# A change to a kernel

A Trainium2 kernel in Tile for eight cores. Each change is traced through the code before it is run; then its result is given, and at the end why.

## The inputs

From the reference program:

~~~python
kernel_name = 'mk_prb_d1_jaxref_r8_6bbae1'
~~~

The reference program's inputs, by name, type and shape, before any split over the cores:

~~~text
L0_attn_x: bfloat16 [32, 256, 128]
L0_attn_Wq: bfloat16 [128, 128]
L0_attn_Wk: bfloat16 [128, 128]
L0_attn_Wv: bfloat16 [128, 128]
L0_attn_Wo: bfloat16 [128, 128]
L0_ffn_ln1_w: bfloat16 [128]
L0_ffn_ln1_b: bfloat16 [128]
L0_ffn_in_proj_w: bfloat16 [384, 128]
L0_ffn_in_proj_b: bfloat16 [384]
L0_ffn_out_proj_w: bfloat16 [128, 128]
L0_ffn_out_proj_b: bfloat16 [128]
L0_ffn_ln2_w: bfloat16 [128]
L0_ffn_ln2_b: bfloat16 [128]
L0_ffn_router_w: bfloat16 [8, 128]
L0_ffn_w1: bfloat16 [8, 128, 256]
L0_ffn_w2: bfloat16 [8, 256, 128]
~~~

## The kernel

This version passes the check below.

~~~python
import ml_dtypes
import numpy as np
import concourse.bass as bass
import concourse.tile as tile
from concourse import mybir
BF = mybir.dt.bfloat16
F32 = mybir.dt.float32
I32 = mybir.dt.int32
ALU = mybir.AluOpType
ACTF = mybir.ActivationFunctionType
AX = mybir.AxisListType
EPS = 1e-5
SH_A = 40.0
SH_B = 32.0
NEG = -30000.0
LIM = 1e32
def input_shard_spec():
    return {}
def _const_table():
    row = np.arange(128)
    ident = np.eye(128, dtype=np.float32)
    pc = ident - 1.0 / 128
    t = row % 32
    s = np.arange(512) % 32
    maskb = np.where(s[None, :] >= t[:, None], 0.0, NEG).astype(np.float32)
    own = (row[:, None] // 32 == np.arange(4)[None, :]).astype(np.float32)
    feat = own * (row[:, None] % 32 < 10)
    m4 = ((row[:, None] % 32) // 8 == np.arange(4)[None, :]).astype(np.float32)
    return np.concatenate([ident, pc, feat, own, m4, maskb], axis=1).astype(ml_dtypes.bfloat16)
def kernel(tc: tile.TileContext, ins: dict, outs: list) -> None:
    nc = tc.nc
    out = outs[0]
    x = ins["L0_attn_x"]
    cbf_d = nc.inline_tensor(_const_table(), name="cbf")
    a_loc = nc.dram_tensor("a_loc", [4, 256, 128], BF, kind="Internal")
    a_all = nc.dram_tensor("a_all", [8, 4, 32, 128], BF, kind="Internal")
    with (
        tc.sbuf_pool(name="cst", bufs=1) as cp,
        tc.sbuf_pool(name="wk", bufs=2) as wp,
        tc.psum_pool(name="ps", bufs=2) as pp,
    ):
        def psm(shape, dt, name):
            return pp.tile(shape, dt, name=name, tag="m", bufs=3)
        def pss(shape, dt, name):
            return pp.tile(shape, dt, name=name, tag="s", bufs=2)
        def psa(shape, dt, name):
            return pp.tile(shape, dt, name=name, tag="a", bufs=1)
        cbf = cp.tile([128, 780], BF, name="cbft")
        wraw = cp.tile([128, 384], BF, name="wraw")
        xa = cp.tile([128, 4, 2, 128], BF, name="xa")
        xb = cp.tile([128, 8, 128], BF, name="xb")
        nc.scalar.dma_start(out=cbf[:, 0:268], in_=cbf_d[:, 0:268])
        pid_s = nc.sync.partition_id()
        nc.gpsimd.dma_start(out=wraw[:, 256:384], in_=ins["L0_attn_Wv"][:, :])
        nc.scalar.dma_start(out=wraw[:, 0:128], in_=ins["L0_attn_Wq"][:, :])
        nc.scalar.dma_start(out=wraw[:, 128:256], in_=ins["L0_attn_Wk"][:, :])
        nc.sync.dma_start(
            out=xa[:, 0, :, :], in_=x[bass.ds(pid_s * 4, 1), :, :].rearrange("o (p c) f -> p (o c) f", c=2))
        nc.sync.dma_start(
            out=xa[:, 1:4, :, :], in_=x[bass.ds(pid_s * 4 + 1, 3), :, :].rearrange("o (p c) f -> p o c f", c=2))
        for j in range(4):
            nc.sync.dma_start(out=xb[32 * j:32 * j + 32, :, :], in_=x[:, bass.ds(pid_s * 32 + j * 8, 8), :])
        ident = cbf[:, 0:128]
        pcen = cbf[:, 128:256]
        selm = cbf[:, 256:264]
        m4 = cbf[:, 264:268]
        maskb = cbf[:, 268:780]
        ipw = cp.tile([128, 3, 128], BF, name="ipw")
        opw = cp.tile([128, 128], BF, name="opw")
        wo = cp.tile([128, 128], BF, name="wo")
        w1 = cp.tile([128, 8, 256], BF, name="w1")
        w2 = cp.tile([128, 16, 128], BF, name="w2")
        vrow = cp.tile([7, 128], BF, name="vrow")
        orow = cp.tile([1, 128], BF, name="orow")
        rw = cp.tile([8, 128], BF, name="rw")
        nc.sync.dma_start(out=ipw[:], in_=ins["L0_ffn_in_proj_w"][:, :].rearrange("(c o) h -> o c h", o=128))
        for i, n in enumerate(("ln1_w", "ln1_b", "ln2_w", "ln2_b")):
            nc.sync.dma_start(out=vrow[i:i + 1, :], in_=ins["L0_ffn_" + n][:].unsqueeze(0))
        nc.sync.dma_start(out=vrow[4:7, :], in_=ins["L0_ffn_in_proj_b"][:].rearrange("(c o) -> c o", o=128))
        nc.sync.dma_start(out=opw[:], in_=ins["L0_ffn_out_proj_w"][:, :])
        nc.sync.dma_start(out=orow[:], in_=ins["L0_ffn_out_proj_b"][:].unsqueeze(0))
        nc.sync.dma_start(out=rw[:], in_=ins["L0_ffn_router_w"][:, :])
        nc.sync.dma_start(out=cbf[:, 268:780], in_=cbf_d[:, 268:780])
        nc.sync.dma_start(out=wo[:], in_=ins["L0_attn_Wo"][:, :])
        for q in range(2):
            nc.sync.dma_start(out=w1[:, 4 * q:4 * q + 4, :], in_=ins["L0_ffn_w1"][4 * q:4 * q + 4, :, :].rearrange("e h f -> h e f"))
        for q in range(2):
            nc.sync.dma_start(
                out=w2[:, 8 * q:8 * q + 8, :],
                in_=ins["L0_ffn_w2"][4 * q:4 * q + 4, :, :].rearrange("e (k f) h -> f (e k) h", f=128),
            )
        tok = cp.tile([128, 4, 2, 48, 32], BF, name="tok")
        onesb = cp.tile([128, 128], BF, name="onesb")
        onesf = cp.tile([128, 1], F32, name="onesf")
        nc.vector.memzero(tok[:, 0, 0, 0:32, :])
        nc.vector.memzero(tok[:, 0, 1, 0:32, :])
        nc.vector.memset(onesb[:], 1.0)
        nc.vector.memset(onesf[:], 1.0)
        vb = cp.tile([128, 8, 16, 9], BF, name="vb")
        for b in range(4):
            if b:
                nc.gpsimd.memzero(tok[:, b, 0, 0:32, :])
                nc.gpsimd.memzero(tok[:, b, 1, 0:32, :])
            for c in range(2):
                nc.gpsimd.memset(tok[:, b, c, 16:32, 10:12], 1.0)
                nc.gpsimd.memset(tok[:, b, c, 32:48, 8:9], 1.0)
        nc.gpsimd.memset(vb[:, :, :, 8:9], 1.0)
        def rsqrt(dst, v, n, name):
            t = cp.tile([128, n], F32, name=name + "t")
            y = cp.tile([128, n], F32, name=name + "y")
            ops = [
                lambda: nc.vector.tensor_scalar(out=t[:].bitcast(I32), in0=v.bitcast(I32), scalar1=1, scalar2=None, op0=ALU.arith_shift_right),
                lambda: nc.vector.tensor_scalar(out=y[:].bitcast(I32), in0=t[:].bitcast(I32), scalar1=-1, scalar2=0x5F375A86, op0=ALU.mult, op1=ALU.add),
            ]
            for it in range(3):
                o = dst if it == 2 else y[:]
                ops += [
                    lambda: nc.vector.scalar_tensor_tensor(out=t[:], in0=y[:], scalar=-0.5, in1=y[:], op0=ALU.mult, op1=ALU.mult),
                    lambda: nc.vector.tensor_tensor(out=t[:], in0=t[:], in1=v, op=ALU.mult),
                    lambda o=o: nc.vector.scalar_tensor_tensor(out=o, in0=t[:], scalar=1.5, in1=y[:], op0=ALU.add, op1=ALU.mult),
                ]
            return ops
        def il(*lists):
            lists = [list(x) for x in lists]
            n = max(len(x) for x in lists)
            done = [0] * len(lists)
            for k in range(1, n + 1):
                for m, x in enumerate(lists):
                    while done[m] < len(x) * k // n:
                        x[done[m]]()
                        done[m] += 1
        sta = cp.tile([128, 8, 6], F32, name="sta")
        mva = cp.tile([128, 8, 2], F32, name="mva")
        va = cp.tile([128, 24], F32, name="va")
        ra = cp.tile([128, 24], F32, name="ra")
        def a_stats(i):
            return [lambda: nc.vector.bn_stats(out=sta[:, i, :], in_=xa[:, i // 2, i % 2, :]),
                    lambda: nc.vector.bn_aggr(out=mva[:, i, :], in_=sta[:, i, :])]
        PE, ACT, DVE = mybir.EngineType.PE, mybir.EngineType.Activation, mybir.EngineType.DVE
        startup = tc.manual_schedule(engines={PE, ACT, DVE})
        startup.__enter__()
        il(a_stats(0), a_stats(1))
        nc.vector.tensor_scalar(out=va[:, 0:2], in0=mva[:, 0:2, 1], scalar1=EPS, scalar2=None, op0=ALU.add)
        wps = psm([128, 384], F32, "wps")
        nc.tensor.matmul(wps[:], lhsT=pcen, rhs=wraw[:], start=True, stop=True)
        wsum = cp.tile([128, 32], F32, name="wsum")
        wv32 = wps[:, 0:256].rearrange("p (h d) -> p h d", d=8)
        wcc = cp.tile([128, 32, 8], F32, name="wcc")
        whi = cp.tile([128, 384], BF, name="whi")
        wlo = cp.tile([128, 256], BF, name="wlo")
        wccf = wcc[:].rearrange("p h d -> p (h d)")
        il([lambda: nc.vector.tensor_reduce(out=wsum[:], in_=wv32, axis=AX.X, op=ALU.add),
            lambda: nc.vector.scalar_tensor_tensor(out=wcc[:], in0=wsum[:].unsqueeze(2).to_broadcast([128, 32, 8]), scalar=-0.125,
                                                   in1=wv32, op0=ALU.mult, op1=ALU.add),
            lambda: nc.vector.tensor_copy(out=whi[:, 0:256], in_=wccf),
            lambda: nc.vector.tensor_tensor(out=wlo[:], in0=wccf, in1=whi[:, 0:256], op=ALU.subtract)],
           rsqrt(ra[:, 0:2], va[:, 0:2], 2, "r0"))
        xta = cp.tile([128, 8, 128], BF, name="xta")
        def a_xt(lo, n):
            tp = psm([128, n, 128], BF, "tpa")
            for i in range(n):
                nc.tensor.transpose(tp[:, i, :], xa[:, (lo + i) // 2, (lo + i) % 2, :], ident)
            nc.scalar.copy(out=xta[:, lo:lo + n, :], in_=tp[:])
        a_xt(0, 2)
        nc.scalar.copy(out=whi[:, 256:384], in_=wps[:, 256:384])
        a_xt(2, 4)
        a_xt(6, 2)
        sumb = cp.tile([128, 2, 8], F32, name="sumb")
        mvb = cp.tile([128, 2, 8], F32, name="mvb")
        msq = cp.tile([128, 8], F32, name="msq")
        junk = cp.tile([128, 128], F32, name="junk")
        xln = cp.tile([128, 8, 128], BF, name="xln")
        xnb = cp.tile([128, 8, 128], F32, name="xnb")
        def b_stats(i):
            nc.scalar.activation(out=junk[:], in_=xb[:, i, :], func=ACTF.Identity, accum_out=sumb[:, 0, i:i + 1])
            nc.scalar.activation(out=junk[:], in_=xb[:, i, :], func=ACTF.Square, accum_out=sumb[:, 1, i:i + 1])
        def norms():
            vv = mvb[:, 1, :]
            return [
                lambda: nc.vector.tensor_scalar(out=mvb[:, 0, :], in0=sumb[:, 0, :], scalar1=1.0 / 128, scalar2=None, op0=ALU.mult),
                lambda: nc.vector.tensor_tensor(out=msq[:], in0=mvb[:, 0, :], in1=mvb[:, 0, :], op=ALU.mult),
                lambda: nc.vector.scalar_tensor_tensor(out=vv, in0=sumb[:, 1, :], scalar=1.0 / 128, in1=msq[:], op0=ALU.mult, op1=ALU.subtract),
                lambda: nc.vector.tensor_scalar(out=va[:, 8:16], in0=vv, scalar1=EPS, scalar2=None, op0=ALU.add),
                lambda: nc.vector.tensor_scalar(out=va[:, 16:24], in0=vv, scalar1=1.0 + EPS, scalar2=EPS * EPS, op0=ALU.mult, op1=ALU.add),
            ] + rsqrt(ra[:, 8:24], va[:, 8:24], 16, "r2")
        def b_xln():
            return [lambda i=i: nc.vector.tensor_scalar(out=xln[:, i, :], in0=xb[:, i, :], scalar1=mvb[:, 0, i:i + 1],
                                                        scalar2=ra[:, 16 + i:17 + i], op0=ALU.subtract, op1=ALU.mult) for i in range(8)]
        def b_xnb(obias):
            for i in range(8):
                nc.gpsimd.tensor_scalar(out=xnb[:, i, :], in0=xb[:, i, :], scalar1=mvb[:, 0, i:i + 1], scalar2=ra[:, 8 + i:9 + i],
                                        op0=ALU.subtract, op1=ALU.mult)
            nc.gpsimd.tensor_tensor(out=xnb[:], in0=xnb[:], in1=obias[:].unsqueeze(1).to_broadcast([128, 8, 128]), op=ALU.add)
        c7 = 1.0 / 7
        sq7 = cp.tile([128, 4, 2, 32], F32, name="sq7")
        sqs = {}
        act_next = []
        def flush_act():
            while act_next:
                act_next.pop(0)()
        def dummy(n, cols=384, alloc=None):
            if n:
                dm = (alloc or psm)([128, 512], F32, "dm")
                for _ in range(n):
                    nc.tensor.matmul(dm[:, 0:cols], lhsT=ident, rhs=wraw[:, 0:cols], start=True, stop=True)
        def a_qkv(b, c):
            if c == 0:
                sqs[b] = wp.tile([128, 2, 256], F32, name="sq")
            sq = sqs[b]
            i = 2 * b + c
            qp = psm([128, 384], F32, "qp")
            nc.tensor.matmul(qp[:], lhsT=xta[:, i, :], rhs=whi[:], start=True, stop=False)
            nc.tensor.matmul(qp[:, 0:256], lhsT=xta[:, i, :], rhs=wlo[:], start=False, stop=True)
            act_next.append(lambda: nc.scalar.activation(out=sq[:, c, :], in_=qp[:, 0:256], func=ACTF.Square, scale=ra[:, i:i + 1]))
            return [lambda: nc.vector.tensor_scalar(
                out=tok[:, b, c, :, 0:8], in0=qp[:].rearrange("p (h d) -> p h d", d=8),
                scalar1=ra[:, i:i + 1], scalar2=None, op0=ALU.mult,
            )]
        def a_var(b):
            sq = sqs[b]
            s7 = sq7[:, b, :, :]
            return [
                lambda: nc.vector.tensor_reduce(out=s7.rearrange("p c h -> p (c h)"), in_=sq[:].rearrange("p c (h d) -> p (c h) d", d=8), axis=AX.X, op=ALU.add),
                lambda: nc.vector.tensor_scalar(out=tok[:, b, :, 16:32, 8], in0=s7[:, :, 16:32], scalar1=c7, scalar2=1e-30, op0=ALU.mult, op1=ALU.add),
                lambda: nc.vector.scalar_tensor_tensor(
                    out=tok[:, b, :, 16:32, 9], in0=s7[:, :, 16:32], scalar=c7, in1=tok[:, b, :, 16:32, 8],
                    op0=ALU.mult, op1=ALU.subtract),
                lambda: nc.vector.tensor_scalar(
                    out=tok[:, b, :, 0:16, 8:10], in0=s7[:, :, 0:16].unsqueeze(3).to_broadcast([128, 2, 16, 2]),
                    scalar1=c7, scalar2=None, op0=ALU.mult),
            ]
        mus = cp.tile([128, 4, 4], F32, name="mus")
        def a_mu1(b):
            s7 = sq7[:, b, :, :]
            kvs = psm([128, 16], F32, "kvs")
            for c in range(2):
                nc.tensor.matmul(kvs[:], lhsT=onesb[:], rhs=tok[:, b, c, 16:32, 8], start=(c == 0), stop=(c == 1))
            u = wp.tile([128, 2, 16], F32, name="u")
            w = wp.tile([128, 2, 16], BF, name="w")
            rk = wp.tile([128, 16], F32, name="rk")
            ws[b] = w
            ops = [
                lambda: nc.vector.reciprocal(out=rk[:], in_=kvs[:]),
                lambda: nc.vector.scalar_tensor_tensor(out=u[:], in0=s7[:, :, 16:32], scalar=256.0 / 28.0,
                                                       in1=rk[:].unsqueeze(1).to_broadcast([128, 2, 16]), op0=ALU.mult, op1=ALU.mult),
                lambda: nc.vector.tensor_scalar(out=u[:], in0=u[:], scalar1=10.0, scalar2=0.1, op0=ALU.min, op1=ALU.max),
            ]
            for p in range(5):
                ops.append(lambda p=p: nc.vector.tensor_tensor(out=w[:] if p == 4 else u[:], in0=u[:], in1=u[:], op=ALU.mult))
            return ops
        def a_mu2(b):
            w = ws[b]
            mup = psm([128, 32], F32, "mup")
            for g in range(4):
                for c in range(2):
                    nc.tensor.matmul(
                        mup[:, g * 4:g * 4 + 4],
                        lhsT=tok[:, b, c, 16 + 4 * g:20 + 4 * g, :].rearrange("p h d -> p (h d)"),
                        rhs=w[:, c, 4 * g:4 * g + 4], start=(c == 0), stop=(c == 1))
            for c in range(2):
                nc.tensor.matmul(mup[:, 16:32], lhsT=onesb[:], rhs=w[:, c, :], start=(c == 0), stop=(c == 1))
            mum = wp.tile([128, 2, 4, 4], F32, name="mum")
            mur = wp.tile([128, 2, 4], F32, name="mur")
            mub = wp.tile([128, 4], BF, name="mub")
            return [
                lambda: nc.vector.tensor_tensor(
                    out=mum[:], in0=mup[:].rearrange("p (a g h) -> p a g h", a=2, g=4),
                    in1=selm.rearrange("p (a h) -> p a h", a=2).unsqueeze(2).to_broadcast([128, 2, 4, 4]), op=ALU.mult),
                lambda: nc.vector.tensor_reduce(out=mur[:], in_=mum[:], axis=AX.X, op=ALU.add),
                lambda: nc.vector.reciprocal(out=mur[:, 1, :], in_=mur[:, 1, :]),
                lambda: nc.vector.tensor_tensor(out=mub[:], in0=mur[:, 0, :], in1=mur[:, 1, :], op=ALU.mult),
                lambda: nc.vector.tensor_copy(out=mus[:, b, :], in_=mub[:]),
            ]
        def a_kt(src, mu, fast=False):
            kt = wp.tile([128, 4, 256], BF, name="kt")
            ktp = psm([128, 4, 256], BF, "ktp")
            for g in range(4):
                for c in range(2):
                    nc.tensor.transpose(ktp[:, g, c * 128:(c + 1) * 128],
                                        src[:, c, 16 + 4 * g:20 + 4 * g, :].rearrange("p h d -> p (h d)"), ident)
            for g in range(4):
                nc.vector.tensor_scalar(out=kt[:, g, :], in0=ktp[:, g, :], scalar1=mu[:, g:g + 1],
                                        scalar2=None, op0=ALU.subtract)
            return kt
        def a_qt(src, eng=None):
            qt = wp.tile([128, 4, 256], BF, name="qt")
            qtp = psm([128, 4, 256], BF, "qtp")
            for g in range(4):
                for c in range(2):
                    nc.tensor.transpose(qtp[:, g, c * 128:(c + 1) * 128],
                                        src[:, c, 4 * g:4 * g + 4, :].rearrange("p h d -> p (h d)"), ident)
            if eng is nc.scalar:
                nc.scalar.copy(out=qt[:], in_=qtp[:])
            else:
                nc.vector.tensor_copy(out=qt[:], in_=qtp[:])
            return qt
        def a_sc(qt, kt, g, hp, banks):
            for c in range(2):
                for hh in range(2):
                    r0 = 32 * (2 * hp + hh)
                    nc.tensor.matmul(
                        banks[hh][:, c * 256:(c + 1) * 256],
                        lhsT=kt[r0:r0 + 12, g, c * 128:(c + 1) * 128],
                        rhs=qt[r0:r0 + 12, g, :], start=True, stop=True)
        def a_ex(sp, shift):
            pt = wp.tile([128, 2, 512], BF, name="pt", bufs=4)
            nc.scalar.activation(out=pt[:], in_=sp[:], func=ACTF.Exp, scale=0.125, bias=-shift)
            return pt
        def a_av(av, pt, src, g, hp):
            for hh in range(2):
                h = 4 * g + 2 * hp + hh
                for cs in range(2):
                    for c in range(2):
                        nc.tensor.matmul(
                            av[:, cs, h, :],
                            lhsT=pt[:, hh, c * 256 + cs * 128:c * 256 + cs * 128 + 128],
                            rhs=src[:, c, 32 + h, 0:9], start=(c == 0), stop=(c == 1))
        chka = cp.tile([128, 4, 2, 16], F32, name="chka")
        chkb = cp.tile([128, 4, 4, 8], F32, name="chkb")
        def a_norm(av, rc):
            nc.vector.reciprocal(out=rc, in_=av[:, :, :, 8])
            ao = wp.tile([128, 2, 16, 8], BF, name="ao")
            nc.vector.tensor_tensor(out=ao[:], in0=av[:, :, :, 0:8], in1=rc.unsqueeze(3).to_broadcast([128, 2, 16, 8]), op=ALU.mult)
            return ao
        def a_tr(ao):
            aop = psm([128, 2, 128], BF, "aop")
            for c in range(2):
                nc.tensor.transpose(aop[:, c, :], ao[:, c, :, :].rearrange("p h d -> p (h d)"), ident)
            aot = wp.tile([128, 2, 128], BF, name="aot")
            nc.vector.tensor_copy(out=aot[:], in_=aop[:])
            return aot
        def a_wo(aot, dst):
            yp = psm([128, 2, 128], F32, "yp")
            for c in range(2):
                nc.tensor.matmul(yp[:, c, :], lhsT=aot[:, c, :], rhs=wo[:], start=True, stop=True)
            ya = wp.tile([128, 2, 128], BF, name="ya")
            nc.vector.tensor_copy(out=ya[:], in_=yp[:])
            nc.sync.dma_start(out=dst, in_=ya[:])
        def count_safe(rc, name):
            n = rc.shape[1]
            cm = cp.tile([128, n], F32, name=name + "cm")
            nc.vector.tensor_scalar(out=cm[:], in0=rc, scalar1=1.0 / LIM, scalar2=None, op0=ALU.is_ge)
            nc.vector.scalar_tensor_tensor(out=cm[:], in0=rc, scalar=LIM, in1=cm[:], op0=ALU.is_le, op1=ALU.mult)
            cs = cp.tile([128, 1], F32, name=name + "cs")
            nc.vector.tensor_reduce(out=cs[:], in_=cm[:], axis=AX.X, op=ALU.add)
            return cs
        def flag_matmul(css):
            cps = psm([1, 1], F32, "cps")
            for k, cs in enumerate(css):
                nc.tensor.matmul(cps[:], lhsT=cs[:], rhs=onesf[:], start=(k == 0), stop=(k == len(css) - 1))
            fl = cp.tile([1, 1], I32, name="fl")
            nc.vector.tensor_scalar(out=fl[:], in0=cps[:], scalar1=2.0 * 128.0 * 128.0, scalar2=None, op0=ALU.not_equal)
            return fl
        def read_flag(fl):
            return nc.values_load(fl[0:1, 0:1], min_val=0, max_val=1)
        def a_exact():
            with tc.For_i(0, 4, 1) as bi:
                src = wp.tile([128, 2, 48, 32], BF, name="srcx", bufs=1)
                tokb = tok[:, bass.ds(bi, 1), :, :, :].rearrange("p o c h d -> p (o c) h d")
                nc.vector.tensor_copy(out=src[:, :, 0:32, :], in_=tokb[:, :, 0:32, :])
                nc.vector.tensor_copy(out=src[:, :, 32:48, 0:9], in_=tokb[:, :, 32:48, 0:9])
                mux = wp.tile([128, 4], F32, name="mux", bufs=1)
                nc.vector.tensor_copy(out=mux[:], in_=mus[:, bass.ds(bi, 1), :].rearrange("p o g -> p (o g)"))
                kt = a_kt(src, mux)
                qt = a_qt(src)
                nm = wp.tile([128, 2, 16], F32, name="nm", bufs=1)
                for g in range(4):
                    for hp in range(2):
                        sp = [psm([128, 2, 256], F32, "spx") for _ in range(2)]
                        for cs in range(2):
                            for hh in range(2):
                                r0 = 32 * (2 * hp + hh)
                                nc.tensor.matmul(sp[hh][:, cs, :], lhsT=qt[r0:r0 + 12, g, cs * 128:(cs + 1) * 128],
                                                 rhs=kt[r0:r0 + 12, g, :], start=True, stop=True)
                        for hh in range(2):
                            nc.vector.tensor_reduce(out=nm[:, :, 4 * g + 2 * hp + hh], in_=sp[hh][:], axis=AX.X, op=ALU.max)
                nmt = wp.tile([128, 2, 16, 32], BF, name="nmt", bufs=1)
                nc.vector.memzero(nmt[:])
                nc.vector.tensor_scalar(out=nmt[:, :, :, 10], in0=nm[:], scalar1=-1.0, scalar2=None, op0=ALU.mult)
                nc.vector.scalar_tensor_tensor(out=nmt[:, :, :, 11], in0=nm[:], scalar=-1.0, in1=nmt[:, :, :, 10],
                                               op0=ALU.mult, op1=ALU.subtract)
                nmp = psm([128, 4, 256], BF, "nmp")
                for g in range(4):
                    for c in range(2):
                        nc.tensor.transpose(nmp[:, g, c * 128:(c + 1) * 128],
                                            nmt[:, c, 4 * g:4 * g + 4, :].rearrange("p h d -> p (h d)"), ident)
                qt2 = wp.tile([128, 4, 256], BF, name="qt2", bufs=1)
                nc.vector.tensor_tensor(out=qt2[:], in0=nmp[:], in1=qt[:], op=ALU.add)
                av = psa([128, 2, 16, 9], F32, "avx")
                for g in range(4):
                    for hp in range(2):
                        sp = [psm([128, 512], F32, "spy") for _ in range(2)]
                        a_sc(qt2, kt, g, hp, sp)
                        pt = wp.tile([128, 2, 512], BF, name="pt", bufs=4)
                        for hh in range(2):
                            nc.scalar.activation(out=pt[:, hh, :], in_=sp[hh][:], func=ACTF.Exp, scale=0.125)
                        a_av(av, pt, src, g, hp)
                rcx = wp.tile([128, 2, 16], F32, name="rcx", bufs=1)
                a_wo(a_tr(a_norm(av, rcx[:])), a_loc[bass.ds(bi, 1), :, :].rearrange("o (p c) f -> p (o c) f", c=2))
        def b_weights():
            tpw = psm([128, 6, 128], BF, "tpw")
            for i in range(3):
                nc.tensor.transpose(tpw[:, i, :], ipw[:, i, :], ident)
            nc.tensor.transpose(tpw[:, 3, :], opw[:], ident)
            nc.tensor.transpose(tpw[:, 4, 0:8], rw[:], ident[0:8, 0:8])
            nc.tensor.transpose(tpw[:, 5, 0:7], vrow[:], ident[0:7, 0:7])
            wts = cp.tile([128, 4, 128], BF, name="wts")
            rwt = cp.tile([128, 8], BF, name="rwt")
            vecf = cp.tile([128, 8], F32, name="vecf")
            m4f = cp.tile([128, 4], F32, name="m4f")
            nc.gpsimd.tensor_copy(out=m4f[:], in_=m4)
            W["wts"], W["rwt"], W["vecf"], W["m4f"] = wts, rwt, vecf, m4f
            return [lambda: nc.vector.tensor_copy(out=wts[:], in_=tpw[:, 0:4, :]),
                    lambda: nc.vector.tensor_copy(out=rwt[:], in_=tpw[:, 4, 0:8]),
                    lambda: nc.vector.tensor_copy(out=vecf[:, 0:7], in_=tpw[:, 5, 0:7])]
        def b_obias(wts, vecf):
            bvrep = cp.tile([128, 128], BF, name="bvrep")
            nc.gpsimd.tensor_copy(out=bvrep[:], in_=vecf[:, 6:7].to_broadcast([128, 128]))
            obp = psm([128, 128], F32, "obp")
            nc.tensor.matmul(obp[:], lhsT=bvrep[:], rhs=wts[:, 3, :], start=True, stop=False)
            nc.tensor.matmul(obp[:], lhsT=onesb[0:1, :], rhs=orow[:], start=False, stop=True)
            obias = cp.tile([128, 128], F32, name="obias")
            nc.vector.tensor_copy(out=obias[:], in_=obp[:])
            return obias
        xlt = cp.tile([128, 8, 128], BF, name="xlt")
        qtb = cp.tile([128, 1024], BF, name="qtb")
        q4 = cp.tile([128, 4, 1024], BF, name="q4")
        ktb0 = cp.tile([128, 1024], BF, name="ktb0")
        ktb = cp.tile([128, 1024], BF, name="ktb")
        xltf = xlt[:].rearrange("p g t -> p (g t)")
        def b_xt(q, vecf):
            tp = psm([128, 4, 128], BF, "tpb")
            for i in range(4):
                nc.tensor.transpose(tp[:, i, :], xln[:, 4 * q + i, :], ident)
            nc.vector.tensor_scalar(out=xlt[:, 4 * q:4 * q + 4, :], in0=tp[:], scalar1=vecf[:, 0:1], scalar2=vecf[:, 1:2],
                                    op0=ALU.mult, op1=ALU.add)
        def b_qk(q, wts, vecf, m4f):
            sl = slice(512 * q, 512 * q + 512)
            p1 = psm([128, 512], F32, "pq")
            nc.tensor.matmul(p1[:], lhsT=wts[:, 0, :], rhs=xltf[:, sl], start=True, stop=True)
            act_next.append(lambda: nc.scalar.activation(out=qtb[:, sl], in_=p1[:], func=ACTF.Identity, bias=vecf[:, 4:5]))
            p2 = psm([128, 512], F32, "pk")
            nc.tensor.matmul(p2[:], lhsT=wts[:, 1, :], rhs=xltf[:, sl], start=True, stop=True)
            nc.vector.tensor_copy(out=ktb0[:, sl], in_=p2[:])
            k3 = ktb0[:, sl].rearrange("p (n s) -> p n s", s=32)
            nc.gpsimd.tensor_tensor(out=ktb[:, sl].rearrange("p (n s) -> p n s", s=32), in0=k3,
                                    in1=k3[:, :, 0:1].to_broadcast([128, 16, 32]), op=ALU.subtract)
        def b_v(q, wts):
            p3 = psm([128, 4, 16, 8], F32, "pv")
            for i in range(4):
                nc.tensor.matmul(p3[:, i, :, :].rearrange("p h d -> p (h d)"), lhsT=xlt[:, 4 * q + i, :], rhs=wts[:, 2, :], start=True, stop=True)
            act_next.append(lambda: nc.scalar.copy(out=vb[:, 4 * q:4 * q + 4, :, 0:8], in_=p3[:]))
        def b_q4(q, m4f):
            sl = slice(512 * q, 512 * q + 512)
            for j in range(4):
                nc.vector.tensor_scalar(out=q4[:, j, sl], in0=qtb[:, sl], scalar1=m4f[:, j:j + 1], scalar2=None, op0=ALU.mult)
        oln = cp.tile([128, 8, 128], BF, name="oln")
        def b_sc(kq, qq, rp, banks):
            for r in range(2):
                nc.tensor.matmul(banks[r], lhsT=ident, rhs=maskb, start=True, stop=False,
                                 skip_group_check=True)
            for g in range(4):
                for r in range(2):
                    r0 = 32 * (2 * rp + r)
                    for j in range(4):
                        n0 = (g * 4 + j) * 32
                        nc.tensor.matmul(
                            banks[r][32 * j:32 * j + 32, 128 * g:128 * g + 128].rearrange("p (h s) -> p h s", h=4),
                            lhsT=kq[r0:r0 + 32, n0:n0 + 32], rhs=qq[r0:r0 + 32, :, n0:n0 + 32],
                            start=False, stop=True, tile_position=(r0, 32 * j), skip_group_check=True)
        def b_av(pb, vq, dst, rc, rp):
            ob = psm([128, 4, 8, 9], F32, "ob")
            for g in range(4):
                for h in range(8):
                    for j in range(4):
                        nc.tensor.matmul(ob[32 * j:32 * j + 32, g, h, :], lhsT=pb[32 * j:32 * j + 32, h // 4, g, h % 4, :],
                                         rhs=vq[32 * j:32 * j + 32, g, 8 * rp + h, :], start=True, stop=True,
                                         tile_position=(32 * j, 32 * j))
            nc.vector.reciprocal(out=rc, in_=ob[:, :, :, 8])
            nc.vector.tensor_tensor(out=dst, in0=ob[:, :, :, 0:8], in1=rc.unsqueeze(3).to_broadcast([128, 4, 8, 8]), op=ALU.mult)
        isq8 = float(1.0 / np.sqrt(8.0))
        def b_ex(sb_):
            pb = wp.tile([128, 2, 4, 4, 32], BF, name="pb")
            nc.scalar.activation(out=pb[:].rearrange("p r g h s -> p (r g h s)"),
                                 in_=sb_[:].rearrange("p r c -> p (r c)"), func=ACTF.Exp, scale=isq8, bias=-SH_B)
            return pb
        oln4 = oln[:].rearrange("p g (r h d) -> p g r h d", r=2, d=8)
        def b_exact():
            with tc.For_i(0, 2, 1) as gi:
                kq = wp.tile([128, 512], BF, name="kqx", bufs=1)
                qq = wp.tile([128, 4, 512], BF, name="qqx", bufs=1)
                vq = wp.tile([128, 4, 16, 9], BF, name="vqx", bufs=1)
                nc.vector.tensor_copy(out=kq[:], in_=ktb[:, bass.ds(gi * 512, 512)])
                nc.vector.tensor_copy(out=qq[:], in_=q4[:, :, bass.ds(gi * 512, 512)])
                nc.vector.tensor_copy(out=vq[:], in_=vb[:, bass.ds(gi * 4, 4), :, :])
                for rp in range(2):
                    sb_ = [psm([128, 512], F32, "sbx") for _ in range(2)]
                    b_sc(kq[:], qq[:], rp, [t[:] for t in sb_])
                    pb = wp.tile([128, 2, 4, 4, 32], BF, name="pb")
                    for r in range(2):
                        s1 = wp.tile([128, 512], F32, name="s1", bufs=1)
                        nc.vector.tensor_copy(out=s1[:], in_=sb_[r][:])
                        s2 = wp.tile([128, 16, 32], F32, name="s2", bufs=1)
                        nc.vector.transpose(out=s2[:].rearrange("p h s -> p (h s)"), in_=s1[:])
                        m1 = wp.tile([128, 16], F32, name="m1", bufs=1)
                        nc.vector.tensor_reduce(out=m1[:], in_=s2[:], axis=AX.X, op=ALU.max)
                        nc.vector.tensor_tensor(out=s2[:], in0=s2[:], in1=m1[:].unsqueeze(2).to_broadcast([128, 16, 32]), op=ALU.subtract)
                        p1 = wp.tile([128, 512], BF, name="p1", bufs=1)
                        nc.scalar.activation(out=p1[:], in_=s2[:].rearrange("p h s -> p (h s)"), func=ACTF.Exp, scale=isq8)
                        nc.vector.transpose(out=pb[:, r, :, :, :].rearrange("p g h s -> p (g h s)"), in_=p1[:])
                    rcx = wp.tile([128, 4, 8], F32, name="rcy", bufs=1)
                    b_av(pb, vq[:], oln4[:, bass.ds(gi * 4, 4), rp, :, :], rcx[:], rp)
        x1 = cp.tile([128, 8, 128], F32, name="x1")
        h2t = cp.tile([128, 8, 128], BF, name="h2t")
        ge = cp.tile([128, 8, 8], F32, name="ge")
        stx = cp.tile([128, 8, 6], F32, name="stx")
        mvx = cp.tile([128, 8, 2], F32, name="mvx")
        olt = cp.tile([128, 8, 128], BF, name="olt")
        h2 = cp.tile([128, 8, 128], BF, name="h2")
        vx = cp.tile([128, 8], F32, name="vx")
        rx = cp.tile([128, 8], F32, name="rx")
        lg = cp.tile([128, 8, 8], F32, name="lg")
        def m_tr(q):
            tp = psm([128, 4, 128], BF, "tpo")
            for i in range(4):
                nc.tensor.transpose(tp[:, i, :], oln[:, 4 * q + i, :], ident)
            nc.vector.tensor_copy(out=olt[:, 4 * q:4 * q + 4, :], in_=tp[:])
        def m_proj(q, wts):
            p = psm([128, 4, 128], F32, "po")
            for i in range(4):
                nc.tensor.matmul(p[:, i, :], lhsT=olt[:, 4 * q + i, :], rhs=wts[:, 3, :], start=True, stop=True)
            nc.vector.tensor_tensor(out=x1[:, 4 * q:4 * q + 4, :], in0=p[:], in1=xnb[:, 4 * q:4 * q + 4, :], op=ALU.add)
        def m_st(q):
            s = slice(4 * q, 4 * q + 4)
            ops = []
            for i in range(4 * q, 4 * q + 4):
                ops.append(lambda i=i: nc.vector.bn_stats(out=stx[:, i, :], in_=x1[:, i, :]))
            for i in range(4 * q, 4 * q + 4):
                ops.append(lambda i=i: nc.vector.bn_aggr(out=mvx[:, i, :], in_=stx[:, i, :]))
            ops.append(lambda: nc.vector.tensor_scalar(out=vx[:, s], in0=mvx[:, s, 1], scalar1=EPS, scalar2=None, op0=ALU.add))
            return ops
        def m_nw(q):
            s = slice(4 * q, 4 * q + 4)
            return rsqrt(rx[:, s], vx[:, s], 4, f"rx{q}")
        def m_h2(q):
            return [lambda i=i: nc.vector.tensor_scalar(out=h2[:, i, :], in0=x1[:, i, :], scalar1=mvx[:, i, 0:1], scalar2=rx[:, i:i + 1],
                                                        op0=ALU.subtract, op1=ALU.mult) for i in range(4 * q, 4 * q + 4)]
        def m_t(q, vecf):
            tp = psm([128, 4, 128], BF, "tph")
            for i in range(4):
                nc.tensor.transpose(tp[:, i, :], h2[:, 4 * q + i, :], ident)
            nc.vector.tensor_scalar(out=h2t[:, 4 * q:4 * q + 4, :], in0=tp[:], scalar1=vecf[:, 2:3], scalar2=vecf[:, 3:4],
                                    op0=ALU.mult, op1=ALU.add)
        def bc8(a):
            return a.unsqueeze(2).to_broadcast([128, 8, 8])
        ls = cp.tile([128, 8, 8], F32, name="ls")
        def m_router1(rwt):
            lp = psm([128, 8, 8], F32, "lp")
            for i in range(8):
                nc.tensor.matmul(lp[:, i, :], lhsT=h2t[:, i, :], rhs=rwt[:], start=True, stop=True)
            nc.vector.tensor_copy(out=lg[:], in_=lp[:])
            lm = cp.tile([128, 8], F32, name="lm")
            nc.vector.tensor_reduce(out=lm[:], in_=lg[:], axis=AX.X, op=ALU.max)
            nc.vector.tensor_tensor(out=ls[:], in0=lg[:], in1=bc8(lm[:]), op=ALU.subtract)
            act_next.append(lambda: nc.scalar.activation(out=ge[:], in_=ls[:], func=ACTF.Exp))
        def m_router2():
            eq = cp.tile([128, 8, 8], F32, name="eq")
            nc.vector.tensor_scalar(out=eq[:], in0=ls[:], scalar1=0.0, scalar2=None, op0=ALU.is_ge)
            l2 = cp.tile([128, 8, 8], F32, name="l2")
            nc.vector.scalar_tensor_tensor(out=l2[:], in0=eq[:], scalar=-1e30, in1=ls[:], op0=ALU.mult, op1=ALU.add)
            t2 = cp.tile([128, 8], F32, name="t2")
            nc.vector.tensor_reduce(out=t2[:], in_=l2[:], axis=AX.X, op=ALU.max)
            nc.vector.tensor_tensor(out=eq[:], in0=ls[:], in1=bc8(t2[:]), op=ALU.is_ge)
            gs = cp.tile([128, 8], F32, name="gs")
            nc.vector.tensor_reduce(out=gs[:], in_=ge[:], axis=AX.X, op=ALU.add)
            nc.vector.reciprocal(out=gs[:], in_=gs[:])
            nc.vector.tensor_tensor(out=ge[:], in0=ge[:], in1=eq[:], op=ALU.mult)
            nc.vector.tensor_tensor(out=ge[:], in0=ge[:], in1=bc8(gs[:]), op=ALU.mult)
        qks = {}
        later = {}
        ws = {}
        W = {}
        def pk(b):
            qks.setdefault(b, [None, None])[1] = a_kt(tok[:, b], mus[:, b, :])
        def pq(b, eng=None):
            qks.setdefault(b, [None, None])[0] = a_qt(tok[:, b], eng)
        dummy(2, 384, psa)
        tk = a_qkv(0, 0) + a_qkv(0, 1)
        for i in range(2):
            b_stats(i)
        flush_act()
        il(tk)
        il(a_var(0)[0:2])
        dummy(3, 384, psa)
        m1 = a_mu1(0)
        for i in range(2, 5):
            b_stats(i)
        wev = b_weights()
        il(m1, a_var(0)[2:] + a_stats(2) + a_stats(3))
        dummy(2, 384, psa)
        pq(0, nc.scalar)
        m2 = a_mu2(0)
        il(m2, wev)
        pk(0)
        for i in range(5, 8):
            b_stats(i)
        il(a_stats(4), a_stats(5), a_stats(6), a_stats(7))
        nc.vector.tensor_scalar(out=va[:, 2:8], in0=mva[:, 2:8, 1], scalar1=EPS, scalar2=None, op0=ALU.add)
        cnts = []
        def f_ob():
            b_xnb(b_obias(W["wts"], W["vecf"]))
        def later_at(i, f):
            later.setdefault(i, []).append(f)
        def qkv(i, b, c, first=()):
            ops = a_qkv(b, c)
            later_at(i + 1, lambda: il(ops, first))
        fill = {
            0: [lambda: il(rsqrt(ra[:, 2:8], va[:, 2:8], 6, "r1"), norms()), lambda: qkv(0, 1, 0)],
            1: [lambda: qkv(1, 1, 1)],
            2: [],
            3: [lambda: il(a_var(1)), lambda: il(a_mu1(1), b_xln()[0:4])],
            4: [],
            5: [lambda: il(a_mu2(1)), lambda: pk(1), lambda: pq(1)],
            6: [lambda: il(b_xln()[4:8]), f_ob],
            7: [lambda: b_xt(0, W["vecf"])],
            8: [lambda: b_xt(1, W["vecf"])],
            9: [lambda: b_qk(0, W["wts"], W["vecf"], W["m4f"])],
            10: [lambda: b_v(0, W["wts"])],
            11: [lambda: b_qk(1, W["wts"], W["vecf"], W["m4f"]), lambda: b_q4(0, W["m4f"])],
            12: [lambda: b_v(1, W["wts"])],
            13: [lambda: b_q4(1, W["m4f"]), lambda: qkv(13, 2, 0)],
            14: [lambda: qkv(14, 2, 1)],
            16: [lambda: il(a_var(2)), lambda: il(a_mu1(2))],
            18: [lambda: il(a_mu2(2)), lambda: pk(2), lambda: pq(2)],
            20: [lambda: qkv(20, 3, 0)],
            21: [lambda: qkv(21, 3, 1), lambda: m_tr(0)],
            22: [lambda: m_tr(1)],
            23: [lambda: il(a_var(3)), lambda: il(a_mu1(3)), lambda: m_proj(0, W["wts"])],
            24: [lambda: m_proj(1, W["wts"])],
            25: [lambda: il(a_mu2(3)), lambda: pk(3), lambda: pq(3)],
            26: [lambda: il(m_st(0))],
            27: [lambda: il(m_nw(0), m_st(1))],
            28: [lambda: il(m_nw(1), m_h2(0))],
            29: [lambda: il(m_h2(1))],
            30: [lambda: m_t(0, W["vecf"])],
            31: [lambda: m_t(1, W["vecf"])],
            32: [lambda: cnts.append(count_safe(chkb[:].rearrange("p u g h -> p (u g h)"), "cb"))],
            33: [lambda: m_router1(W["rwt"])],
            34: [lambda: cnts.append(count_safe(chka[:, 0:3, :, :].rearrange("p b c h -> p (b c h)"), "ca"))],
            35: [m_router2],
        }
        steps = [("a", b, g, hp) for b in range(4) for g in range(4) for hp in range(2)]
        for k, at in enumerate((14, 15, 17, 18)):
            steps.insert(at, ("b", k // 2, k % 2, k))
        sps = {}
        avs = {}
        def sc(i):
            if i < len(steps):
                kind, p, q, r = steps[i]
                sps[i] = pss([128, 2, 512], F32, "sp")
                banks = [sps[i][:, k, :] for k in range(2)]
                if kind == "a":
                    a_sc(*qks[p], q, r, banks)
                else:
                    b_sc(ktb[:, 512 * p:512 * p + 512], q4[:, :, 512 * p:512 * p + 512], q, banks)
        def fin_a(i, p):
            ao = a_norm(avs[p], chka[:, p, :, :])
            def tr():
                aot = a_tr(ao)
                later_at(i + 4, lambda: a_wo(aot, a_loc[p, :, :].rearrange("(p c) f -> p c f", c=2)))
            later_at(i + 2, tr)
        res = cp.tile([128, 8, 128], F32, name="res")
        hid = cp.tile([128, 16, 1024], BF, name="hid")
        h2f = h2t[:].rearrange("p g t -> p (g t)")
        fin = cp.tile([128, 8, 128], BF, name="fin")
        every = cp.tile([128, 8, 1024], BF, name="every")
        xr = cp.tile([128, 8, 128], BF, name="xr")
        chunks = ((0, 4), (4, 3), (7, 1))
        per = (1, 1, 4)
        def expert_h(q, u, exact=False):
            i0, n = chunks[q]
            ne = per[q]
            if exact:
                hs = [psm([128, 512], F32, "hpx")[:, 0:128 * n] for _ in range(2)]
            else:
                hp_ = pss([128, 2, 512], F32, "hp")
                hv = hp_[:, :, 0:128 * n] if ne == 1 else hp_[:].rearrange("p a (b t) -> p (a b) t", t=128)
                hs = [hv[:, k, :] for k in range(2 * ne)]
            for k in range(2 * ne):
                e = ne * u + k // 2
                nc.tensor.matmul(hs[k], lhsT=w1[:, e, (k % 2) * 128:(k % 2) * 128 + 128],
                                 rhs=h2f[:, 128 * i0:128 * (i0 + n)], start=True, stop=True)
            dst = hid[:, 2 * ne * u:2 * ne * u + 2 * ne, 128 * i0:128 * (i0 + n)]
            if exact:
                for k in range(2):
                    nc.scalar.activation(out=dst[:, k, :], in_=hs[k], func=ACTF.Gelu)
            else:
                nc.scalar.activation(out=dst, in_=hv, func=ACTF.Gelu)
        def expert_p(q, u):
            i0, n = chunks[q]
            ne = per[q]
            ep = psm([128, ne, n, 128], F32, "ep")
            for de in range(ne):
                e = ne * u + de
                for di in range(n):
                    i = i0 + di
                    for k in range(2):
                        nc.tensor.matmul(ep[:, de, di, :], lhsT=hid[:, 2 * e + k, i * 128:i * 128 + 128], rhs=w2[:, 2 * e + k, :],
                                         start=(k == 0), stop=(k == 1))
            return ep
        def expert_s(q, u, ep, last):
            i0, n = chunks[q]
            ne = per[q]
            for de in range(ne):
                e = ne * u + de
                for di in range(n):
                    i = i0 + di
                    dst = fin if last and de == ne - 1 else res
                    nc.vector.scalar_tensor_tensor(out=dst[:, i, :], in0=ep[:, de, di, :], scalar=ge[:, i, e:e + 1],
                                                   in1=res[:, i, :], op0=ALU.mult, op1=ALU.add)
        def expert_g(q, u, ep):
            i0, n = chunks[q]
            ne = per[q]
            yg = wp.tile([128, ne, n, 128], BF, name="yg")
            g = ge[:, i0:i0 + n, ne * u:ne * u + ne].rearrange("p i e -> p e i")
            nc.vector.tensor_tensor(out=yg[:], in0=ep[:], in1=g.unsqueeze(3).to_broadcast([128, ne, n, 128]), op=ALU.mult)
            return yg
        def expert_a(q, u, yg, acc, first, last):
            i0, n = chunks[q]
            ne = per[q]
            for de in range(ne):
                nc.tensor.matmul(acc[:], lhsT=ident, rhs=yg[:, de, :, :].rearrange("p i f -> p (i f)"),
                                 start=first and de == 0, stop=last and de == ne - 1)
        def gather(q):
            i0, n = chunks[q]
            ev = every[:, :, 128 * i0:128 * (i0 + n)]
            with tc.collective(replica_groups=[list(range(8))], shared_outs=[ev], sems=1) as cc:
                (recv,) = cc.sems
                inc = cc.remote_dma_broadcast_einops(
                    ev, fin[:, i0:i0 + n, :].rearrange("p g f -> p (g f)"), remote_sem=recv, repeat="R p f -> S p R f")
                cc.wait_inc(recv, inc, acquire=[ev])
            for j in range(4):
                (nc.scalar if q == 2 and j % 2 else nc.sync).dma_start(
                    out=out[:, :, :].rearrange("s (r j g) f -> j s r (g f)", j=4, g=8)[j, :, :, 128 * i0:128 * (i0 + n)],
                    in_=every[32 * j:32 * j + 32, :, 128 * i0:128 * (i0 + n)])
        def init_res():
            nc.gpsimd.tensor_tensor(out=res[:], in0=x1[:], in1=xb[:], op=ALU.add)
        def exact_all():
            b_exact()
            for q in range(2):
                m_tr(q)
                m_proj(q, W["wts"])
                il(m_st(q))
                il(m_nw(q))
                il(m_h2(q))
                m_t(q, W["vecf"])
            m_router1(W["rwt"])
            flush_act()
            m_router2()
            init_res()
            a_exact()
            expert_h(0, 0, True)
            expert_h(0, 1, True)
        def exchange_a():
            with tc.collective(replica_groups=[list(range(8))], shared_outs=[a_all[:]], sems=1) as cc:
                (recv,) = cc.sems
                inc = cc.remote_dma_broadcast_einops(
                    a_all[:].flatten(), a_loc[:].flatten(), remote_sem=recv, rearrange="R (b S c) -> S (R b c)", sizes={"b": 4})
                cc.wait_inc(recv, inc, acquire=[a_all[:]])
            for j in range(4):
                nc.sync.dma_start(
                    out=xr[32 * j:32 * j + 32, :, :],
                    in_=a_all[:, :, 8 * j:8 * j + 8, :].rearrange("r b n f -> (r b) n f"))
            nc.gpsimd.tensor_tensor(out=res[:, 4:8, :], in0=res[:, 4:8, :], in1=xr[:, 4:8, :], op=ALU.add)
        startup.__exit__(None, None, None)
        with tc.manual_schedule(engines={PE, ACT, DVE}):
            sc(0)
            sc(1)
            for i, (kind, p, q, r) in enumerate(steps):
                pt = a_ex(sps.pop(i), SH_A) if kind == "a" else b_ex(sps.pop(i))
                flush_act()
                for f in later.pop(i, []) + fill.get(i, []):
                    f()
                sc(i + 2)
                if kind == "a":
                    if q == 0 and r == 0:
                        avs[p] = psa([128, 2, 16, 9], F32, "av")
                    a_av(avs[p], pt, tok[:, p], q, r)
                    if q == 3 and r == 1:
                        fin_a(i, p)
                else:
                    b_av(pt, vb[:, 4 * p:4 * p + 4, :, :], oln4[:, 4 * p:4 * p + 4, q, :, :], chkb[:, r, :, :], q)
            flush_act()
            init_res()
            units = [(q, u) for q in range(3) for u in range(8 // per[q])]
            npe = (3, 3, 0)
            acc = {}
            pend = []
            def flush():
                while pend:
                    pend.pop(0)()
            def add_acc(q):
                i0, n = chunks[q]
                rs = res[:, i0:i0 + n, :].rearrange("p i f -> p (i f)")
                nc.vector.tensor_tensor(out=rs, in0=acc[q][:], in1=rs, op=ALU.add)
            expert_h(*units[0])
            cnts.append(count_safe(chka[:, 3, :, :].rearrange("p c h -> p (c h)"), "cz"))
            fl = flag_matmul(cnts)
            expert_h(*units[1])
            for k in range(5):
                for f in later.pop(len(steps) + k, []):
                    f()
            flag = read_flag(fl)
            with tc.If(flag != 0):
                exact_all()
            exchange_a()
            for t, (q, u) in enumerate(units):
                nu = 8 // per[q]
                i0, n = chunks[q]
                if 2 <= t + 1 < len(units):
                    expert_h(*units[t + 1])
                ep = expert_p(q, u)
                flush()
                if u < npe[q]:
                    if u == 0:
                        acc[q] = psa([128, 128 * n], F32, "acc")
                    yg = expert_g(q, u, ep)
                    def accumulate(q=q, u=u, yg=yg):
                        expert_a(q, u, yg, acc[q], u == 0, u == npe[q] - 1)
                        if u == npe[q] - 1:
                            add_acc(q)
                    pend.append(accumulate)
                else:
                    expert_s(q, u, ep, q > 0 and u == nu - 1)
                if u == nu - 1:
                    if q == 0:
                        nc.gpsimd.tensor_tensor(out=fin[:, 0:4, :], in0=res[:, 0:4, :], in1=xr[:, 0:4, :], op=ALU.add)
                    gather(q)
~~~

## The check

Each version is built for the chip and then run in the instruction-level simulator with its race detector on. The run must end, and the outputs must be finite and agree with the reference within bounds. A version can fail by a data race, a semaphore race, a deadlock, NaN or inf, wrong values, a read of memory that it has not written, or a refusal by the build. The simulator fills memory that was never written with NaN and refuses most reads of bytes that still belong to an earlier tile. Tile gives a tile its slot at its first write; tiles of one tag take their slots in the order in which the code first writes them, while other ready work may be reordered; a deadlock over slots is found when the kernel is built.

## Change 1, to the kernel above

~~~diff
--- before.py
+++ after.py
@@ -106,20 +106,7 @@
                 nc.gpsimd.memset(tok[:, b, c, 32:48, 8:9], 1.0)
         nc.gpsimd.memset(vb[:, :, :, 8:9], 1.0)
         def rsqrt(dst, v, n, name):
-            t = cp.tile([128, n], F32, name=name + "t")
-            y = cp.tile([128, n], F32, name=name + "y")
-            ops = [
-                lambda: nc.vector.tensor_scalar(out=t[:].bitcast(I32), in0=v.bitcast(I32), scalar1=1, scalar2=None, op0=ALU.arith_shift_right),
-                lambda: nc.vector.tensor_scalar(out=y[:].bitcast(I32), in0=t[:].bitcast(I32), scalar1=-1, scalar2=0x5F375A86, op0=ALU.mult, op1=ALU.add),
-            ]
-            for it in range(3):
-                o = dst if it == 2 else y[:]
-                ops += [
-                    lambda: nc.vector.scalar_tensor_tensor(out=t[:], in0=y[:], scalar=-0.5, in1=y[:], op0=ALU.mult, op1=ALU.mult),
-                    lambda: nc.vector.tensor_tensor(out=t[:], in0=t[:], in1=v, op=ALU.mult),
-                    lambda o=o: nc.vector.scalar_tensor_tensor(out=o, in0=t[:], scalar=1.5, in1=y[:], op0=ALU.add, op1=ALU.mult),
-                ]
-            return ops
+            return [lambda: nc.gpsimd.tensor_scalar(out=dst, in0=v, scalar1=-0.5, scalar2=None, op0=ALU.pow)]
         def il(*lists):
             lists = [list(x) for x in lists]
             n = max(len(x) for x in lists)
@@ -245,8 +232,7 @@
                                                        in1=rk[:].unsqueeze(1).to_broadcast([128, 2, 16]), op0=ALU.mult, op1=ALU.mult),
                 lambda: nc.vector.tensor_scalar(out=u[:], in0=u[:], scalar1=10.0, scalar2=0.1, op0=ALU.min, op1=ALU.max),
             ]
-            for p in range(5):
-                ops.append(lambda p=p: nc.vector.tensor_tensor(out=w[:] if p == 4 else u[:], in0=u[:], in1=u[:], op=ALU.mult))
+            ops.append(lambda: nc.gpsimd.tensor_scalar(out=w[:], in0=u[:], scalar1=32.0, scalar2=None, op0=ALU.pow))
             return ops
         def a_mu2(b):
             w = ws[b]
~~~

### Trace

1. The diff, hunk by hunk.
   - Hunk 1: `rsqrt` drops its scratch tiles `t` and `y` (tags such as "r0t" and "r0y" in pool `cst`) and its eleven DVE ops. It now returns one `nc.gpsimd.tensor_scalar(out=dst, in0=v, scalar1=-0.5, ..., op0=ALU.pow)`. Callers are "r0" (`ra[:, 0:2]`), "r1" (`ra[:, 2:8]`), "r2" (`ra[:, 8:24]`), and "rx0" and "rx1" (`rx[:, 0:4]`, `rx[:, 4:8]`).
   - Hunk 2: in `a_mu1` the five DVE squarings from `u` to `w` become one GpSimd `pow` with exponent 32, with `u` F32 [128,2,16] and `w` BF16 of the same shape.

2. Is the new operand set legal for GpSimd? The Trainium skill's PSUM page states that GpSimd cannot touch PSUM. Every `v` is a slice of `va` or `vx`, and every `dst` a slice of `ra` or `rx`; all four are `cp` tiles in SBUF. `u` and `w` come from `wp`, also SBUF. The kernel already runs `nc.gpsimd.tensor_scalar` in `b_xnb` on F32 SBUF slices. The skill does not say whether `pow` is accepted there, so some build risk stays; no printed line refuses it.

3. Does the closure capture the right values? The lambda uses `dst` and `v`, which are parameters of that `rsqrt` call and are not rebound, so each list holds its own pair. In `a_mu1`, `u` and `w` are locals of one call. The removed `p=p` binding has no remaining reader.

4. `il` with shorter lists. The first call pairs four ops with one: n=4, and the single op runs when `1 * k // 4` reaches 1, at k=4. It therefore follows the `wlo` subtract in traced order. Its input `va[:, 0:2]` was written before `wps`.
   - In fill 0, `norms()` has 5+1=6 ops and "r1" has 1. At k=6 both remaining ops run: "r1" first, then "r2". The `va[:, 8:24]` writes are ops 4 and 5, so they precede "r2".
   - At step 27, `il(m_nw(0), m_st(1))` has lists of 1 and 9, so "rx0" comes at k=9. `vx[:, 0:4]` was written at step 26.
   - At step 28, `il(m_nw(1), m_h2(0))` has 1 and 4. `m_h2(0)` reads `rx[:, 0:4]`, issued at 27; `m_h2(1)` reads `rx[:, 4:8]` at 29, after "rx1" at 28.

   Every consumer is traced after its producer.

5. The consumers of `ra`. `tk` at startup reads `ra[:, 0:1]` and `ra[:, 1:2]` after the first `il`. `qkv(0, 1, 0)` is called after "r1" in fill 0, and its Square is flushed at step 1. `b_xln` starts at step 3 and reads columns 16 to 23; `b_xnb` at step 6 reads columns 8 to 15. All columns 0 to 23 are covered by 0:2, 2:8 and 8:24, so no NaN column is read.

6. Does the move from DVE to GpSimd open a race? Formerly DVE wrote `ra` and DVE, ACT and GpSimd read it; now all three read a GpSimd write. Tile records accesses per tile and emits the waits itself for each cross-engine pair, so the removed same-engine chain takes no hand-written wait with it. For `b_xnb`, a GpSimd read of a GpSimd write, the Trainium skill's GPSIMD page warns only about partitions written by a different core. Both instructions use the same 128 partitions in the same mapping, so each core reads its own sixteen; what orders the pair is Tile's wait, since Tile tracks `ra` for two GpSimd instructions too.

7. `a_mu1` interleaving. `m1` now has 3+1=4 ops, against `a_var(0)[2:] + a_stats(2) + a_stats(3)` with 2+2+2=6. At n=6 the `m1` ops fall at k=2, 3, 5, 6. `reciprocal` still reads `kvs`, whose matmuls read `tok[:, b, c, 16:32, 8]`, written by `a_var(0)[0:2]` earlier. The `w` write comes last in the list, and `a_mu2(0)` reads `ws[0]` afterwards, beyond `pq(0, nc.scalar)`. For b=1 the lists are 4 and 4, with `a_mu2(1)` at step 5. For b=3, `a_mu1(3)` is at 23 and `a_mu2(3)` at 25.

8. Slots of `u` and `w`, two each. `w` of batch 2 reuses batch 0's slot. The last read of batch 0's `w` is the `mup` matmuls before the main loop, far ahead of step 16. `u` of batch 2 reuses the slot whose last reader is now the GpSimd pow of batch 0. That pow waits on nothing later, so the release is reachable. The tag order of `kvs`, `tpw`, `qtp` and `mup` on "m" is unaltered.

9. Can the extra GpSimd work close a waiting cycle? PE, ACT and DVE run in written order under `manual_schedule`; GpSimd is placed by the scheduler. Each new pow depends only on DVE ops traced before it, and those ops depend on nothing traced after the pow. The written order thus satisfies all dependencies. The startup memsets on GpSimd have no inputs, and the later `xnb`, `bvrep` and `ktb` work depends on earlier items. The cost is latency.

10. Values. `va` adds EPS to a variance, and `va[:, 16:24]` adds EPS squared, so the bases are positive apart from rounding the old version shared. Pow −0.5 is the function that the three Newton steps approximated. For `w`, five squarings give u^(2^5)=u^32, matching the exponent. `u` is clipped to 0.1..10, so results lie in 1e-32..1e32, inside F32 and BF16 range. The old code rounded to BF16 only at the last squaring; the new write rounds once too.

11. The exact branch. `m_nw(q)` inside `tc.If` now issues a GpSimd pow between `m_st` and `m_h2`; `init_res` and `b_exact` leave `vx` alone, and Tile orders the chain. Removing scratch shrinks SBUF use.

12. Weighing. No fault was followed to a failure. The riskiest new access is the GpSimd write of `w` read by the PE matmuls in `a_mu2`, closed by Tile's tracked dependency on `w[:]` and by `ws[b] = w` naming the same tile. The residual doubt is acceptance and accuracy of `pow` on GpSimd. The forecast is that the version passes.

Verdict before the run: it passes the check (chance of passing: 88 in 100).

### Result

The version was refused by the build.

~~~text
AssertionError: tensor_scalar on nc.gpsimd: op0=pow and op1=bypass must each be one of bypass, add, subtract, mult, max, min, is_equal, is_gt, is_ge, is_le, is_lt, the Pool engine's TENSOR_SCALAR op set (neuron-cc: NCC_IXCG966 "Instruction engine check failed (Pool)"; a bit-vector op pair is a Vector-engine-only form there, NCC_IBIR766). not_equal and the bit-vector ops run on nc.vector.tensor_scalar; divide, pow, mod and abs_max on neither engine's tensor_scalar
~~~

## Trying a fix

The message refuses `op0=pow` in a `tensor_scalar` on `nc.gpsimd`; `op1=bypass` is the unset second op and is allowed. `pow` is missing from the Pool list, and the message says that neither engine's `tensor_scalar` has it. Change 1 wrote it twice: in `rsqrt`, first reached through "r0" in the startup `il`, and in `a_mu1` with exponent 32. Moving the calls to `nc.vector` would therefore not help. A repair has to form both powers from permitted ops while leaving the work on GpSimd. Five multiplies give u^32, since 2^5 = 32. Three Newton steps need only `mult` and `add`. Their seed needs a right shift, which the message places on `nc.vector`, so the two seed ops return there.

~~~diff
--- before.py
+++ after.py
@@ -107,5 +107,19 @@
         nc.gpsimd.memset(vb[:, :, :, 8:9], 1.0)
         def rsqrt(dst, v, n, name):
-            return [lambda: nc.gpsimd.tensor_scalar(out=dst, in0=v, scalar1=-0.5, scalar2=None, op0=ALU.pow)]
+            t = cp.tile([128, n], F32, name=name + "t")
+            y = cp.tile([128, n], F32, name=name + "y")
+            ops = [
+                lambda: nc.vector.tensor_scalar(out=t[:].bitcast(I32), in0=v.bitcast(I32), scalar1=1, scalar2=None, op0=ALU.arith_shift_right),
+                lambda: nc.vector.tensor_scalar(out=y[:].bitcast(I32), in0=t[:].bitcast(I32), scalar1=-1, scalar2=0x5F375A86, op0=ALU.mult, op1=ALU.add),
+            ]
+            for it in range(3):
+                o = dst if it == 2 else y[:]
+                ops += [
+                    lambda: nc.gpsimd.tensor_tensor(out=t[:], in0=y[:], in1=y[:], op=ALU.mult),
+                    lambda: nc.gpsimd.tensor_tensor(out=t[:], in0=t[:], in1=v, op=ALU.mult),
+                    lambda: nc.gpsimd.tensor_scalar(out=t[:], in0=t[:], scalar1=-0.5, scalar2=1.5, op0=ALU.mult, op1=ALU.add),
+                    lambda o=o: nc.gpsimd.tensor_tensor(out=o, in0=t[:], in1=y[:], op=ALU.mult),
+                ]
+            return ops
         def il(*lists):
             lists = [list(x) for x in lists]
@@ -233,5 +247,6 @@
                 lambda: nc.vector.tensor_scalar(out=u[:], in0=u[:], scalar1=10.0, scalar2=0.1, op0=ALU.min, op1=ALU.max),
             ]
-            ops.append(lambda: nc.gpsimd.tensor_scalar(out=w[:], in0=u[:], scalar1=32.0, scalar2=None, op0=ALU.pow))
+            for p in range(5):
+                ops.append(lambda p=p: nc.gpsimd.tensor_tensor(out=w[:] if p == 4 else u[:], in0=u[:], in1=u[:], op=ALU.mult))
             return ops
         def a_mu2(b):
~~~

No `pow` remains, and the GpSimd `tensor_scalar` uses `mult` and `add`, both in the printed list. Scaling by -0.5 is exact, so moving it after the product with `v` keeps the values. Each `rsqrt` list has 2 + 3 * 4 = 14 ops, whose order `il` keeps, and the scratch tiles take the space they had in the passing kernel. Acceptance of `mult` in a GpSimd `tensor_tensor` is unproven but likely, and Tile orders the crossings between engines. Chance of passing: 89 in 100.

The patched version passed the check.

The build accepts both rewritten sites and the check passes; the patched version was not run on a chip. It cures the fault, but gives up the single-instruction powers. "A repair has to form both powers from permitted ops" is too strong: the list binds only `tensor_scalar`. "so the two seed ops return there" follows from the message for the shift alone; the second uses `mult` and `add`, both listed, so it could be tried on GpSimd.

## Why change 1 failed

The deciding rule, which comes from the build's message, is that each ALU op of a `tensor_scalar` must belong to the op set of the engine that issues it. Before the change, these lines kept to it: the inverse root was built on DVE from a shift, multiplies and adds, and the 32nd power from five squarings, so no instruction asked for a power.

On a chip. The build refuses this version, so no program exists and nothing reaches a chip.

The trace in hindsight. Step 2 is where the trace fell short. It asked whether the operands were legal, checked SBUF against PSUM, and then wrote "no printed line refuses it" of `pow`. The support offered was `nc.gpsimd.tensor_scalar` in `b_xnb`, but that call uses `ALU.subtract` and `ALU.mult`, so it says nothing of `pow`. Nor does it run on F32 slices throughout, as step 2 says: its `in0` is a slice of `xb`, a BF16 tile. Step 2 recorded a build risk and left open whether an accepted instruction accepts every `ALU` member; the forecast of 88 in 100 gave that risk little weight. The code showed `op0=ALU.pow` at both new sites, while no other line of the kernel uses `pow` on any engine; knowledge of the op set was then enough. Step 12 named the doubt yet ranked the `w` handover above it.

Step 9 says that each new pow depends only on DVE ops, which is false for `w`: the pow of batch 2 writes the slot that step 8 gives to batch 0's `w`, so it also waits for the PE matmuls of `a_mu2(0)`. Those matmuls are traced earlier, so its conclusion does not turn on this. The build stopped before it could test that conclusion for the failing version. The patched version passed with other GpSimd chains at both sites, and its run showed no second fault.

To carry over. When an edit moves a `tensor_scalar` to another engine or gives it a new ALU op, check `op0` and `op1` themselves against that instruction's permitted set on the engine that issues it. An existing call of the same instruction with `subtract` and `mult` does not vouch for `pow`.
